# Reordering the GpSimd statistics of the first layer-norm pair: slot order, semaphore counts and one deferred slot

A Trainium2 kernel in raw Bass, reviewed for correctness before it was run.

## The reference

~~~python
import numpy as np
import jax
import jax.numpy as jnp
def _softmax(x, axis=-1):
    return jax.nn.softmax(x, axis=axis)
def _gelu(x):
    return jax.nn.gelu(x, approximate=True)
def _silu(x):
    return jax.nn.silu(x)
def _sigmoid(x):
    return jax.nn.sigmoid(x)
def _layernorm(x, axis=-1, eps=1e-05):
    m = jnp.mean(x, axis=axis, keepdims=True)
    v = jnp.var(x, axis=axis, keepdims=True)
    return (x - m) / jnp.sqrt(v + eps)
def _scatter_add(tgt, idx, src, axis=0):
    return tgt.at[idx].add(src)
def _segment_sum(src, seg, n):
    return jax.ops.segment_sum(src, seg, n)
kernel_name = 'mk_sandwich_d2_jaxref_r8_0720e9'
def setup_inputs(seed: int=0):
    np.random.seed(seed)
    _w = jnp.asarray
    def _L0_attn_setup():
        import jax, jax.numpy as jnp
        import numpy as np
        D_MODEL = 256
        N_HEADS = 16
        D_K = 128
        EPS = 1e-05
        ROPE_BASE = 10000.0
        def rope(x):
            b, s, h, d = x.shape
            d2 = d // 2
            theta = 1.0 / ROPE_BASE ** (jnp.arange(0, d, 2, dtype=jnp.float32) / d)
            pos = jnp.arange(s, dtype=jnp.float32)
            freqs = pos[:, None] * theta[None, :]
            freqs = jnp.concatenate([freqs, freqs], axis=-1)
            cos = jnp.cos(freqs)[None, :, None, :]
            sin = jnp.sin(freqs)[None, :, None, :]
            x_rot = jnp.concatenate([-x[..., d2:], x[..., :d2]], axis=-1)
            return x * cos + x_rot * sin
        key = jax.random.key(seed)
        ks = jax.random.split(key, 10)
        hd = N_HEADS * D_K
        def xavier(k, shape):
            fan_in, fan_out = (shape[1], shape[0])
            lim = np.sqrt(6.0 / (fan_in + fan_out))
            return jax.random.uniform(k, shape, jnp.float32, -lim, lim)
        return {'h': jax.random.normal(ks[0], (2, 256, D_MODEL), jnp.float32), 'wq': xavier(ks[1], (hd, D_MODEL)), 'bq': jnp.zeros((hd,), jnp.float32), 'wk': xavier(ks[2], (hd, D_MODEL)), 'bk': jnp.zeros((hd,), jnp.float32), 'wv': xavier(ks[3], (hd, D_MODEL)), 'bv': jnp.zeros((hd,), jnp.float32), 'wo': xavier(ks[4], (D_MODEL, hd)), 'bo': jnp.zeros((D_MODEL,), jnp.float32), 'ln_g': jnp.ones((D_MODEL,), jnp.float32), 'ln_b': jnp.zeros((D_MODEL,), jnp.float32)}
    _L0_attn_in = _L0_attn_setup()
    def _L0_ffn_setup():
        import jax, jax.numpy as jnp
        import numpy as np
        BLOCK_SIZE = 32
        HIDDEN_SIZE = 256
        MLP_DIM = 2048
        NVFP4_LUT = jnp.array([0.0, 0.5, 1.0, 1.5, 2.0, 3.0, 4.0, 6.0, 0.0, -0.5, -1.0, -1.5, -2.0, -3.0, -4.0, -6.0], dtype=jnp.float32)
        def dequant_nvfp4(W_packed, scales, block=BLOCK_SIZE):
            N = W_packed.shape[0]
            low = W_packed & 15
            high = W_packed >> 4 & 15
            idx = jnp.stack([low, high], axis=-1).reshape(N, -1)
            vals = NVFP4_LUT[idx]
            K = vals.shape[1]
            vals = vals.reshape(N, K // block, block) * scales[:, :, None]
            return vals.reshape(N, K)
        key = jax.random.key(seed)
        ks = jax.random.split(key, 7)
        x = jax.random.normal(ks[0], (4, 32, HIDDEN_SIZE), dtype=jnp.float32)
        gate_W_packed = jax.random.randint(ks[1], (MLP_DIM, HIDDEN_SIZE // 2), 0, 32, dtype=jnp.int32)
        gate_scales = jax.random.uniform(ks[2], (MLP_DIM, HIDDEN_SIZE // BLOCK_SIZE), dtype=jnp.float32) * 0.1 + 0.001
        up_W_packed = jax.random.randint(ks[3], (MLP_DIM, HIDDEN_SIZE // 2), 0, 32, dtype=jnp.int32)
        up_scales = jax.random.uniform(ks[4], (MLP_DIM, HIDDEN_SIZE // BLOCK_SIZE), dtype=jnp.float32) * 0.1 + 0.001
        down_W_packed = jax.random.randint(ks[5], (HIDDEN_SIZE, MLP_DIM // 2), 0, 32, dtype=jnp.int32)
        down_scales = jax.random.uniform(ks[6], (HIDDEN_SIZE, MLP_DIM // BLOCK_SIZE), dtype=jnp.float32) * 0.1 + 0.001
        return {'x': x, 'gate_W_packed': gate_W_packed, 'gate_scales': gate_scales, 'up_W_packed': up_W_packed, 'up_scales': up_scales, 'down_W_packed': down_W_packed, 'down_scales': down_scales}
    _L0_ffn_in = _L0_ffn_setup()
    def _L1_attn_setup():
        import jax, jax.numpy as jnp
        import numpy as np
        B, L, D, H = (4, 512, 256, 16)
        HD = D // H
        EPS = 1e-09
        def phi(x):
            return jax.nn.elu(x) + 1.0
        key = jax.random.key(seed)
        k1, k2, k3 = jax.random.split(key, 3)
        x = jax.random.normal(k1, (B, L, D), dtype=jnp.float32)
        W_qkv = jax.random.normal(k2, (3 * D, D), dtype=jnp.float32) * D ** (-0.5)
        W_out = jax.random.normal(k3, (D, D), dtype=jnp.float32) * D ** (-0.5)
        return {'x': x, 'W_qkv': W_qkv, 'W_out': W_out}
    _L1_attn_in = _L1_attn_setup()
    def _L1_ffn_setup():
        import jax, jax.numpy as jnp
        import numpy as np
        HIDDEN = 256
        INTER = 688
        LUT_SIZE = 16
        def _ghost_linear(x, idx, lut):
            w = lut[idx]
            return jnp.einsum('bsh,oh->bso', x, w)
        key = jax.random.key(seed)
        k_x, k_lut, k_g, k_u, k_d = jax.random.split(key, 5)
        x = jax.random.normal(k_x, (2, 512, HIDDEN), dtype=jnp.float32)
        lut = jax.random.normal(k_lut, (LUT_SIZE,), dtype=jnp.float32) * 0.02
        gate_idx = jax.random.randint(k_g, (INTER, HIDDEN), 0, LUT_SIZE, dtype=jnp.int32)
        up_idx = jax.random.randint(k_u, (INTER, HIDDEN), 0, LUT_SIZE, dtype=jnp.int32)
        down_idx = jax.random.randint(k_d, (HIDDEN, INTER), 0, LUT_SIZE, dtype=jnp.int32)
        return {'x': x, 'lut': lut, 'gate_idx': gate_idx, 'up_idx': up_idx, 'down_idx': down_idx}
    _L1_ffn_in = _L1_ffn_setup()
    _d = {'L0_attn_h': _L0_attn_in['h'], 'L0_attn_wq': _L0_attn_in['wq'], 'L0_attn_bq': _L0_attn_in['bq'], 'L0_attn_wk': _L0_attn_in['wk'], 'L0_attn_bk': _L0_attn_in['bk'], 'L0_attn_wv': _L0_attn_in['wv'], 'L0_attn_bv': _L0_attn_in['bv'], 'L0_attn_wo': _L0_attn_in['wo'], 'L0_attn_bo': _L0_attn_in['bo'], 'L0_attn_ln_g': _L0_attn_in['ln_g'], 'L0_attn_ln_b': _L0_attn_in['ln_b'], 'L0_ffn_gate_W_packed': _L0_ffn_in['gate_W_packed'], 'L0_ffn_gate_scales': _L0_ffn_in['gate_scales'], 'L0_ffn_up_W_packed': _L0_ffn_in['up_W_packed'], 'L0_ffn_up_scales': _L0_ffn_in['up_scales'], 'L0_ffn_down_W_packed': _L0_ffn_in['down_W_packed'], 'L0_ffn_down_scales': _L0_ffn_in['down_scales'], 'L1_attn_W_qkv': _L1_attn_in['W_qkv'], 'L1_attn_W_out': _L1_attn_in['W_out'], 'L1_ffn_lut': _L1_ffn_in['lut'], 'L1_ffn_gate_idx': _L1_ffn_in['gate_idx'], 'L1_ffn_up_idx': _L1_ffn_in['up_idx'], 'L1_ffn_down_idx': _L1_ffn_in['down_idx']}
    _x0 = _d['L0_attn_h']
    _d['L0_attn_h'] = jax.random.normal(jax.random.fold_in(jax.random.key(seed), 1), (2, 512, 256), dtype=_x0.dtype)
    del _x0
    return _d
def reference(L0_attn_h, L0_attn_wq, L0_attn_bq, L0_attn_wk, L0_attn_bk, L0_attn_wv, L0_attn_bv, L0_attn_wo, L0_attn_bo, L0_attn_ln_g, L0_attn_ln_b, L0_ffn_gate_W_packed, L0_ffn_gate_scales, L0_ffn_up_W_packed, L0_ffn_up_scales, L0_ffn_down_W_packed, L0_ffn_down_scales, L1_attn_W_qkv, L1_attn_W_out, L1_ffn_lut, L1_ffn_gate_idx, L1_ffn_up_idx, L1_ffn_down_idx):
    def _L0_attn_ref(h, wq, bq, wk, bk, wv, bv, wo, bo, ln_g, ln_b):
        import jax, jax.numpy as jnp
        import numpy as np
        D_MODEL = 256
        N_HEADS = 16
        D_K = 128
        EPS = 1e-05
        ROPE_BASE = 10000.0
        def rope(x):
            b, s, h, d = x.shape
            d2 = d // 2
            theta = 1.0 / ROPE_BASE ** (jnp.arange(0, d, 2, dtype=jnp.float32) / d)
            pos = jnp.arange(s, dtype=jnp.float32)
            freqs = pos[:, None] * theta[None, :]
            freqs = jnp.concatenate([freqs, freqs], axis=-1)
            cos = jnp.cos(freqs)[None, :, None, :]
            sin = jnp.sin(freqs)[None, :, None, :]
            x_rot = jnp.concatenate([-x[..., d2:], x[..., :d2]], axis=-1)
            return x * cos + x_rot * sin
        residual = h
        mu = jnp.mean(h, axis=-1, keepdims=True)
        var = jnp.mean(jnp.square(h - mu), axis=-1, keepdims=True)
        x = (h - mu) * jax.lax.rsqrt(var + EPS) * ln_g + ln_b
        b, s, _ = x.shape
        q = (x @ wq.T + bq).reshape(b, s, N_HEADS, D_K)
        k = (x @ wk.T + bk).reshape(b, s, N_HEADS, D_K)
        v = (x @ wv.T + bv).reshape(b, s, N_HEADS, D_K)
        q = rope(q)
        k = rope(k)
        scale = 1.0 / np.sqrt(D_K)
        attn = jnp.einsum('bihd,bjhd->bhij', q, k) * scale
        causal = jnp.triu(jnp.ones((s, s), dtype=bool), k=1)
        attn = jnp.where(causal[None, None], -jnp.inf, attn)
        attn = jax.nn.softmax(attn, axis=-1)
        o = jnp.einsum('bhij,bjhd->bihd', attn, v).reshape(b, s, N_HEADS * D_K)
        return o @ wo.T + bo + residual
    def _L0_ffn_ref(x, gate_W_packed, gate_scales, up_W_packed, up_scales, down_W_packed, down_scales):
        import jax, jax.numpy as jnp
        import numpy as np
        BLOCK_SIZE = 32
        HIDDEN_SIZE = 256
        MLP_DIM = 2048
        NVFP4_LUT = jnp.array([0.0, 0.5, 1.0, 1.5, 2.0, 3.0, 4.0, 6.0, 0.0, -0.5, -1.0, -1.5, -2.0, -3.0, -4.0, -6.0], dtype=jnp.float32)
        def dequant_nvfp4(W_packed, scales, block=BLOCK_SIZE):
            N = W_packed.shape[0]
            low = W_packed & 15
            high = W_packed >> 4 & 15
            idx = jnp.stack([low, high], axis=-1).reshape(N, -1)
            vals = NVFP4_LUT[idx]
            K = vals.shape[1]
            vals = vals.reshape(N, K // block, block) * scales[:, :, None]
            return vals.reshape(N, K)
        B, S, H = x.shape
        xt = x.reshape(B * S, H)
        Wg = dequant_nvfp4(gate_W_packed, gate_scales)
        Wu = dequant_nvfp4(up_W_packed, up_scales)
        Wd = dequant_nvfp4(down_W_packed, down_scales)
        gate = jnp.einsum('th,nh->tn', xt, Wg)
        up = jnp.einsum('th,nh->tn', xt, Wu)
        gelu = jnp.tanh(0.7978845608028654 * (gate + 0.044715 * gate ** 3)) * gate * 0.5 + gate * 0.5
        inter = gelu * up
        out = jnp.einsum('tn,hn->th', inter, Wd)
        return out.reshape(B, S, H)
    def _L1_attn_ref(x, W_qkv, W_out):
        import jax, jax.numpy as jnp
        import numpy as np
        B, L, D, H = (4, 512, 256, 16)
        HD = D // H
        EPS = 1e-09
        def phi(x):
            return jax.nn.elu(x) + 1.0
        b, l, d = x.shape
        qkv = x @ W_qkv.T
        q, k, v = jnp.split(qkv, 3, axis=-1)
        q = q.reshape(b, l, H, HD).transpose(0, 2, 1, 3)
        k = k.reshape(b, l, H, HD).transpose(0, 2, 1, 3)
        v = v.reshape(b, l, H, HD).transpose(0, 2, 1, 3)
        q = phi(q)
        k = phi(k)
        kv_cumsum = jnp.cumsum(k * v, axis=2)
        k_cumsum = jnp.cumsum(k, axis=2)
        out = q * kv_cumsum / (q * k_cumsum + EPS)
        out = out.transpose(0, 2, 1, 3).reshape(b, l, d)
        return out @ W_out.T * HD ** (-0.5)
    def _L1_ffn_ref(x, lut, gate_idx, up_idx, down_idx):
        import jax, jax.numpy as jnp
        import numpy as np
        HIDDEN = 256
        INTER = 688
        LUT_SIZE = 16
        def _ghost_linear(x, idx, lut):
            w = lut[idx]
            return jnp.einsum('bsh,oh->bso', x, w)
        gate = _ghost_linear(x, gate_idx, lut)
        up = _ghost_linear(x, up_idx, lut)
        h = jax.nn.silu(gate) * up
        return _ghost_linear(h, down_idx, lut)
    x = L0_attn_h
    x = x + _layernorm(_L0_attn_ref(_layernorm(x, axis=-1), L0_attn_wq, L0_attn_bq, L0_attn_wk, L0_attn_bk, L0_attn_wv, L0_attn_bv, L0_attn_wo, L0_attn_bo, L0_attn_ln_g, L0_attn_ln_b), axis=-1)
    x = x + _layernorm(_L0_ffn_ref(_layernorm(x, axis=-1), L0_ffn_gate_W_packed, L0_ffn_gate_scales, L0_ffn_up_W_packed, L0_ffn_up_scales, L0_ffn_down_W_packed, L0_ffn_down_scales), axis=-1)
    x = x + _layernorm(_L1_attn_ref(_layernorm(x, axis=-1), L1_attn_W_qkv, L1_attn_W_out), axis=-1)
    x = x + _layernorm(_L1_ffn_ref(_layernorm(x, axis=-1), L1_ffn_lut, L1_ffn_gate_idx, L1_ffn_up_idx, L1_ffn_down_idx), axis=-1)
    return x
_drawn_inputs = setup_inputs
def setup_inputs(seed=0):
    import zlib
    import numpy as np
    out = dict(_drawn_inputs(seed))
    spreads = {'L0_attn_bq': (0.0, 0.8),
     'L0_attn_bk': (0.0, 0.8),
     'L0_attn_bv': (0.0, 0.1),
     'L0_attn_bo': (0.0, 0.1),
     'L0_attn_ln_g': (1.0, 0.6),
     'L0_attn_ln_b': (0.0, 0.1)}
    factors = {'L0_attn_wq': 4.982, 'L0_attn_wk': 4.585}
    for name, (base, spread) in spreads.items():
        noise = np.random.default_rng([zlib.crc32(name.encode()), seed]).standard_normal(out[name].shape)
        drawn = base * np.exp(spread * noise) if base else spread * noise
        out[name] = jnp.asarray(drawn.astype(out[name].dtype))
    for name, factor in factors.items():
        out[name] = (out[name] * factor).astype(out[name].dtype)
    return out
~~~

## The kernel before

This version passed the check below.

Parts that the change does not touch are left out, as marked.

~~~python
from contextlib import ExitStack
import concourse.bass as bass
from concourse import mybir
ALU = mybir.AluOpType
ACT = mybir.ActivationFunctionType
AX_X = mybir.AxisListType.X
F32 = mybir.dt.float32
F16 = mybir.dt.float16
BF16 = mybir.dt.bfloat16
FP8 = mybir.dt.float8e4
I32 = mybir.dt.int32
U16 = mybir.dt.uint16
U8 = mybir.dt.uint8
P = 128
B, S, D = 2, 512, 256
TPB = S // P
KC = D // P
HEADS, DK = 16, 128
HD = HEADS * DK
LN_EPS = 1e-5
MASKED = -1e30
X_SCALE = 16.0
W_SCALE = 256.0
P_SCALE = 64.0
UNITS = B * HEADS
TRI = TPB * (TPB + 1) // 2
W_COLS = 1024
W_PIECES = HEADS + 2
GROUP = 6
LATE_LOWS = (4, 5, 7, 8, 10, 11, 13, 14, 16, 18, 20, 21)
LOWS_AT = {**{s: (s + 3,) for s in range(-1, GROUP - 3)}, **{s: (GROUP + i,) for i, s in enumerate(LATE_LOWS)}}
FIRST, OTHER = 1, 0
RESIDUAL_STEPS = (8, 9, 10, 11, 12, 13, 14, 15)
X0_NORM_AT = {6: (FIRST, "xa"), 11: (OTHER, "xa")}
BYTES_AT = (23, 24, 27, 28)
X0_TURN_AT = {0: 0, 1: 1}
LOW_HALVES_AT = {-1: ((), ((0, 1), (2, 0))), 0: (((1, 1),), ((3, 0),)), 1: (((2, 1),), ((4, 0),)), 2: (((3, 1),), ((5, 0),)),
                 3: (((4, 1),), ((5, 1),)), **{s: (((GROUP + i, 0),), ((GROUP + i, 1),)) for i, s in enumerate(LATE_LOWS)}}
LOW_HALVES = ((0, 0), (1, 0)) + tuple(p for parts in LOW_HALVES_AT.values() for part in parts for p in part)
FREED_AT = {1: (2,), 2: (3,), 3: (4,), 4: (5, 6), **{s: (GROUP + i,) for i, s in enumerate(LATE_LOWS) if i}}
DONE = GROUP + HEADS
POWER_AT = (DONE + 3, DONE + 7)
UNPACKED_AT = (DONE + 3, DONE + 7)
MLP = 2048
M_TILES = MLP // P
NIBBLES = 2
Q_BLOCK = 32
Q_ROWS = Q_BLOCK // NIBBLES
Q_COLS = 512
Q_PIECES = 3 * MLP // Q_COLS
UNPACK_AT = {2: 3, 4: 4, 7: 5}
SCALED_AT = {0: 4, 1: 5, 3: 6, 4: 7, 5: 8, 6: 9, 8: 10, 9: 11}
HIGH_AT = {0: 3, 1: 4, 2: 5, 4: 6, 5: 7, 6: 8, 7: 9, 9: 10, 10: 11}
ENTRIES_AT = {4: 0, 6: 2, 8: 4, 11: 6}
FP4_AS_FP8 = 64.0
DW = 1024
FT = D // P
ATT_SCALE = 16.0
CUM_EPS = 1e-9
OUT1_SCALE = (D // 16) ** -0.5
FFN_SCALE = 1 / W_SCALE
ATT1_SCALE = OUT1_SCALE / (ATT_SCALE * W_SCALE)
INTER = 688
I_TILES = -(-INTER // P)
LUT = 16
GU_COLS = KC * 2 * INTER
DOWN_COLS = I_TILES * D
HALF = P // 2
CHUNKS = tuple((c, min(512, GU_COLS - c)) for c in range(0, GU_COLS, 512)) + tuple(
    (GU_COLS + c, 512) for c in range(0, DOWN_COLS, 512))
PAIRS = len(CHUNKS)
LOOKUPS = 2 * PAIRS
HIT_AT = {12: 0, 13: 1, 14: 2, 15: 3, 16: 4, 18: 5, 20: 6, 25: 7, 28: 8}
LOOKED_UP_AT = {14: 0, 15: 1, 16: 2, 17: 3, 18: 4, 19: 5, 24: 6, 31: 7, 32: 8}
CODES_AT = {9: 0, 11: 1, 13: 2, 14: 3, 15: 4, 16: 5, 19: 6, 21: 7, 26: 8}
GATE_PAIRS = -(-GU_COLS // 512)
UNIT = S // 2
A_UNITS = 2 * B
ROWS_OF = ((0, TPB), (TPB, 2 * TPB), (TPB, TPB + 2), (TPB + 2, 2 * TPB))
RUN1, RUN2, RUN3, RUN4 = 0, M_TILES, B * M_TILES, B * M_TILES + I_TILES
RUN2_HALF = M_TILES // 2
RUN4_HALF = I_TILES // 2
EVENTS = ((0, 0, "y"), (0, 0, "x"), (0, 1, "y"), (0, 1, "x"), (1, 0, "y"), (1, 0, "x"), (1, 2, "y"), (1, 2, "x"),
          (2, 0, "y"), (2, 0, "x"), (1, 3, "y"), (1, 3, "x"), (2, 2, "y"), (2, 2, "x"), (2, 3, "y"), (2, 3, "x"),
          (3, 0, "y"), (3, 2, "y"), (3, 3, "y"))
SHIFTED = tuple(e for e in EVENTS if e[:2] in ((0, 0), (0, 1), (1, 0), (1, 2), (2, 0), (2, 2)))
COPIED = ((0, 0), (0, 1), (3, 0))
SUMS = ((0, 0), (0, 1), (1, 3), (3, 0), (2, 3), (3, 2), (3, 3))
ADDS = ((0, 1), (1, 0), (1, 2), (2, 0), (1, 3), (2, 2), (2, 3), (3, 0), (3, 2), (3, 3))
TURNS = ((0, 0), (0, 1), (1, 0), (1, 1))
HALF_TURNS = ((2, 0), (2, 1), (2, 2), (3, 0), (3, 1), (2, 3), (3, 2), (3, 3))
def sandwich(nc, x_in, per_head, bqT, bkT, bvT, bo, gT, bT, ropes, w1T, packed, scales, codes, lut, out):
    with ExitStack() as ctx:
        def sb(name, shape, dt):
            return ctx.enter_context(nc.sbuf_tensor(name, shape, dt))
        def sem(name):
            return ctx.enter_context(nc.semaphore(name))
        bank = [ctx.enter_context(nc.psum_tensor(f"bank{i}", [P, 512], F32)) for i in range(8)]
        acc_bank, row_bank, proj_bank, o_bank = bank[0:2], bank[2:6], bank[6], bank[7]
        S_bank, T_bank = row_bank[0:2], row_bank[2:4]
        x = sb("x", [P, B * TPB, D], F32)
        xa = sb("xa", [P, B * TPB, D], F32)
        nrm = sb("nrm", [P, B * TPB, D], F32)
        stats = sb("stats", [P, B * TPB, 6], F32)
        mv = sb("mv", [P, B * TPB, 2], F32)
        mv0 = sb("mv0", [P, TPB, 2], F32)
        std0 = sb("std0", [P, TPB], F32)
        less_mean0 = sb("less_mean0", [P, B, TPB], F32)
        square0 = sb("square0", [P, TPB], F32)
        var0 = sb("var0", [P, 4, TPB], F32)
        rstd0 = sb("rstd0", [P, 4, TPB], F32)
        shift0 = sb("shift0", [P, 4, TPB], F32)
        eps_twice = sb("eps_twice", [P, 1], F32)
        var_eps = sb("var_eps", [P, B * TPB], F32)
        minus_half = sb("minus_half", [P, B * TPB], F32)
        rstd = sb("rstd", [P, B * TPB], F32)
        shift = sb("shift", [P, B * TPB], F32)
        eps_ln = sb("eps_ln", [P, 1], F32)
        unread = sb("unread", [P, 1], F32)
        xT = sb("xT", [P, 2, S], F32)
        stage = sb("stage", [P, 4, W_COLS], F32)
        xTh = sb("xTh", [P, KC, B * S], F16)
# ... lines 123 to 255 left out
        d_rstd0 = sem("d_rstd0")
        a_mean0 = sem("a_mean0")
        a_square0 = sem("a_square0")
        g_var0 = sem("g_var0")
        g_norm0 = sem("g_norm0")
        g_mean0 = sem("g_mean0")
        d_qkl = sem("d_qkl")
# ... lines 263 to 319 left out
        def event(phase, part, what):
            return EVENTS.index((phase, part, what))
        def rows_of(part):
            return range(*ROWS_OF[part])
        def row_slice(part):
            return slice(*ROWS_OF[part])
        def y_halves(phase, part):
            passes = [e[:2] for e in SHIFTED if e[2] == "y"]
            return sum(len(rows_of(q)) // 2 for _, q in passes[:passes.index((phase, part))])
        def x_pass(phase, part):
            return [e[:2] for e in SHIFTED if e[2] == "x"].index((phase, part))
        def turn_bank(phase, b, c):
            return proj_bank if (phase, b) == (1, 0) else side_bank[c]
        def half_bank(phase, u):
            return side_bank[{(2, 1): 1, (3, 1): 1, (2, 3): 1}.get((phase, u), 0)]
        def half_turn(phase, u):
            return B * len(TURNS) + HALF_TURNS.index((phase, u))
        def qkv_bank(u, i):
            return side_bank[((0, 1, 0), (1, 0, 1), (1, 0, 1), (1, 0, 1))[u][i]]
# ... lines 339 to 353 left out
        STEPS = range(-2, UNITS + 2)
# ... lines 355 to 358 left out
        def halves_done(j, half):
            return LOW_HALVES.index((j, half)) + 1
        def lows_done(j):
            return max(halves_done(j, half) for half in range(2))
        def there(u):
            return 0 <= u < UNITS
        def head(u):
            if u < GROUP:
                return FIRST, u, u % 2
            if u < DONE:
                return OTHER, u - GROUP, u % 2
            return FIRST, u - HEADS, u % 2
        def place(b):
            return (FIRST, OTHER).index(b)
        def is_new(u):
            return u < GROUP or 2 * GROUP <= u < DONE
        @block.sync
        def _(sp):
# ... lines 377 to 389 left out
            def turn(u):
                b, h, p = head(u)
                for q in range(TPB):
                    sp.wait_ge(d_pl, TPB * u + q + 1)
                    if q == 0 and u >= 2:
                        sp.wait_ge(t_pv, u - 1)
                    sp.dma_start_transpose(
                        pT[:, p, 0:q + 1, :, q * P:(q + 1) * P].rearrange("p k i n -> p (k i) n"),
                        row_parts[q].rearrange("p k i n -> p (k i n)")).then_inc(s_pT[q], 16)
            for t in (0, 2):
                row = FIRST * TPB + t
                sp.dma_start(x[:, row, :], x_tok[:, row, :]).then_inc(s_first[t], 16)
            load_w(0)
            sp.dma_start(rope[:, :, :], ropes.rearrange("f p s -> p f s")).then_inc(s_rope, 16)
            for dst, src in ((bias_q, bqT), (bias_k, bkT), (bias_v, bvT)):
                sp.dma_start(dst[:, :], src).then_inc(s_small, 16)
            load_w(1)
            load_x(OTHER)
            load_w(2)
            load_w(3)
            sp.dma_start(bo_row[:, :], bo.partition_broadcast(P)).then_inc(s_bo, 16)
            for s in STEPS:
                if s == UNITS - 1:
                    load_fp4(4)
                    load_fp4(5)
                if s in (-1, 0):
                    load_w(5 + s)
                if there(s):
                    turn(s)
                for j in FREED_AT.get(s, ()):
                    if j + 4 < W_PIECES:
                        load_w(j + 4)
                if s == DONE:
                    sp.dma_start(lut_row[:, :], lut.partition_broadcast(P)).then_inc(s_lut, 16)
                    sp.wait_ge(d_wl, len(LOW_HALVES))
                    for j in range(4):
                        load_fp4(j)
            for j in range(6, Q_PIECES):
                load_fp4(j)
            sp.wait_ge(d_acc, B)
            sp.wait_ge(g_w32, 2 * NIBBLES)
            for s in range(LOOKUPS):
                if s >= 4:
                    sp.wait_ge(a_idx16, s // 2 - 1)
                c0, n, rows, _, _ = lookup(s)
                for h in range(2):
                    sp.dma_start(idx[h * HALF:(h + 1) * HALF, s % 4, 0:n], codes[rows, c0:c0 + n]).then_inc(s_idx[s % 4], 16)
            for part in (0, 2, 3):
                rows = row_slice(part)
                sp.wait_ge(d_x, ADDS.index((3, part)) + 1)
                sp.dma_start(out_tok[:, rows, :], x[:, rows, :]).then_inc(s_out, 16)
            sp.wait_ge(s_out, 16 * 3)
        @block.gpsimd
        def _(pool):
            pool.memset(identf[:, :], 0.0).then_inc(g_const, 1)
            pool.memset(identb[:, :], 0.0).then_inc(g_const, 1)
            pool.memset(maskb[:, :], 0.0).then_inc(g_const, 1)
            pool.memset(eps_ln[:, :], LN_EPS).then_inc(g_const, 1)
            pool.memset(minus_half[:, :], -0.5).then_inc(g_const, 1)
            pool.memset(zerob[:, :], 0.0).then_inc(g_const, 1)
            pool.memset(eps_twice[:, :], LN_EPS ** 2).then_inc(g_const, 1)
            pool.wait_ge(g_const, 7)
            for m in (identf, identb):
                pool.affine_select(out=m[:, :], in_=m[:, :], compare_op=ALU.not_equal, fill=1.0, base=0,
                                   pattern=[[-1, P]], channel_multiplier=1).then_inc(g_ident, 1)
            pool.affine_select(out=maskb[:, :], in_=maskb[:, :], compare_op=ALU.is_ge, fill=MASKED, base=0,
                               pattern=[[-1, P]], channel_multiplier=1).then_inc(g_ident, 1)
            pool.wait_ge(g_ident, 3)
            pool.tensor_tensor(twice[:, :], identf[:, 0:HALF], identf[:, HALF:P], ALU.add).then_inc(g_twice, 1)
            def residual(i):
                b = (FIRST, OTHER)[i // TPB]
                t = b * TPB + i % TPB
                pool.wait_ge(s_bo, 16)
                pool.wait_ge(a_xa, place(b) + 1)
                pool.wait_ge(d_part, 1)
                pool.tensor_tensor(xa[:, t, :], xa[:, t, :], bo_row[:, :], ALU.add).then_inc(g_res, 1)
            def rotate(u):
                b, h, p = head(u)
                low, high = slice(0, HALF), slice(HALF, P)
                cos_a, sin_a, cos_b, sin_b = (turned[:, p, i, :] for i in range(4))
                pool.wait_ge(d_rope, 2 * u + 2)
                if u > 1:
                    pool.wait_ge(g_qkl, 2 * u - 2)
                else:
                    pool.wait_ge(d_qkl, 2)
                    pool.wait_ge(g_norm0, 3)
                if u - 2 in RESIDUAL_STEPS:
                    pool.wait_ge(g_res, RESIDUAL_STEPS.index(u - 2) + 1)
                for w, part in enumerate((low, high)):
                    pool.tensor_tensor(rr[low, w, :], cos_a[part], sin_b[part], ALU.subtract)
                    pool.tensor_tensor(rr[high, w, :], cos_b[part], sin_a[part], ALU.add).then_inc(g_rot, 1)
            def low_qk(u):
                b, h, p = head(u)
                pool.wait_ge(g_rot, rotations(u, 1))
                for w in range(2):
                    pool.wait_ge(a_qkh, 2 * u + w + 1)
                    pool.tensor_tensor(qkl[:, p, w, :], rr[:, w, :], qkh[:, p, w, :], ALU.subtract).then_inc(g_qkl, 1)
            def norm0(i, b, var, scale, eps):
                n = 2 * (0, 0, 1, 2)[i]
                pool.tensor_scalar(var0[:, i, :], var, scale, eps, ALU.mult, ALU.add).then_inc(g_var0, 1)
                pool.wait_ge(g_var0, n + 1)
                pool.tensor_tensor(rstd0[:, i, :], var0[:, i, :], minus_half[:, 0:TPB], ALU.pow).then_inc(g_var0, 1)
                pool.wait_ge(g_var0, n + 2)
                pool.tensor_tensor(shift0[:, i, :], less_mean0[:, b, :], rstd0[:, i, :], ALU.mult).then_inc(g_norm0, 1)
            def norms0():
                pool.wait_ge(a_square0, 1)
                pool.wait_ge(a_mean0, 1)
                norm0(1, OTHER, square0[:, :], (1.0 + LN_EPS) / D, LN_EPS ** 2)
                norm0(2 + OTHER, OTHER, square0[:, :], 1.0 / D, LN_EPS)
                pool.wait_ge(d_var0, 1)
                pool.tensor_scalar(less_mean0[:, FIRST, :], mv0[:, :, 0], -1.0, None, ALU.mult).then_inc(g_mean0, 1)
                pool.wait_ge(g_mean0, 1)
                norm0(2 + FIRST, FIRST, mv0[:, :, 1], 1.0, LN_EPS)
            def step(s):
                if s == -1:
                    norms0()
                if there(s + 1) and s >= 0:
                    rotate(s + 1)
                    low_qk(s + 1)
                if s in RESIDUAL_STEPS:
                    residual(RESIDUAL_STEPS.index(s))
            def scaled(j):
                pool.wait_ge(d_bits, 2 * (j // 2) + 2)
                if j >= 3:
                    pool.wait_ge(d_fl, j - 2)
                for c in range(NIBBLES):
                    code = bits_of(j // 2)[:, c, j % 2, :].bitcast(FP8)
                    pool.tensor_tensor(w32[j % 3][:, c, :], code, scl[:, j % 4, :], ALU.mult).then_inc(g_w32, 1)
            def low_inter(n, rows=P):
                pool.wait_ge(a_ih, n + 1)
                pool.tensor_tensor(il[n % 2][0:rows, :], inter[0:rows, n % 2, :], ih[n % 2][0:rows, :],
                                   ALU.subtract).then_inc(g_il, 1)
            def weights_of(u):
                rows = phi[u % 2][:, 1, :]
                pool.wait_ge(d_ksum, u + 1)
                pool.wait_ge(d_phi, 2 * u + 2)
                if u:
                    pool.wait_ge(d_att, u)
                pool.tensor_tensor(den, rows, k_sum, ALU.mult).then_inc(g_den, 1)
                pool.wait_ge(d_cum, u + 1)
                pool.tensor_tensor(num, rows, kv_sum, ALU.mult).then_inc(g_num, 1)
            def rstd_of(phase, part, what):
                n, rows = event(phase, part, what), row_slice(part)
                scale = 1.0 if what == "x" or (phase, part) in COPIED else ATT1_SCALE if phase == 2 else FFN_SCALE
                pool.wait_ge(d_var, n + 1)
                pool.tensor_scalar(var_eps[:, rows], mv[:, rows, 1], LN_EPS / scale ** 2, None, ALU.add).then_inc(g_var, 1)
                pool.wait_ge(g_var, n + 1)
                pool.tensor_tensor(rstd[:, rows], var_eps[:, rows], minus_half[:, rows], ALU.pow).then_inc(g_rstd, 1)
                pool.wait_ge(g_rstd, n + 1)
            def low_att(u):
                pool.wait_ge(a_atth, u + 1)
                if u >= 2:
                    pool.wait_ge(t_out1, u - 1)
                pool.tensor_tensor(attl[u % 2], att, atth[u % 2], ALU.subtract).then_inc(g_attl, 1)
            for s in STEPS:
                step(s)
                if s in POWER_AT:
                    rstd_of(0, 0, "yx"[POWER_AT.index(s)])
            pool.wait_ge(g_qkl, 2 * (UNITS - 1))
            for j in range(4):
                scaled(j)
            for m in range(M_TILES):
                low_inter(m)
                if m == 2:
                    rstd_of(0, 1, "y")
                if m == 7:
                    rstd_of(0, 1, "x")
                if m in SCALED_AT:
                    scaled(SCALED_AT[m])
            for m in range(M_TILES):
                low_inter(RUN2 + m)
                if m == 0:
                    rstd_of(1, 0, "y")
                if m == 1:
                    rstd_of(1, 0, "x")
                if m == 5:
                    weights_of(0)
                if m == 7:
                    low_att(0)
                    weights_of(1)
                if m == 8:
                    rstd_of(1, 2, "y")
                    low_att(1)
                if m == 9:
                    rstd_of(1, 2, "x")
                if m == 10:
                    rstd_of(2, 0, "y")
                if m == 11:
                    rstd_of(2, 0, "x")
                if m == 14:
                    weights_of(2)
            for m in range(I_TILES):
                if m == 0:
                    low_att(2)
                low_inter(RUN3 + m, i_rows(m))
                if m == 0:
                    rstd_of(1, 3, "y")
                    rstd_of(1, 3, "x")
                if m == 1:
                    rstd_of(2, 2, "y")
                if m == 2:
                    rstd_of(2, 2, "x")
                if m == 3:
                    weights_of(3)
                if m == 5:
                    low_att(3)
            for m in range(I_TILES):
                low_inter(RUN4 + m)
                if m == 0:
                    rstd_of(2, 3, "y")
                    rstd_of(2, 3, "x")
                if m == 3:
                    rstd_of(3, 0, "y")
                if m == 4:
                    rstd_of(3, 2, "y")
            rstd_of(3, 3, "y")
        @block.scalar
        def _(act):
            for t in (1, 3):
                row = FIRST * TPB + t
                act.dma_start(x[:, row, :], x_tok[:, row, :]).then_inc(s_first[t], 16)
            for dst, src in ((ln_g, gT), (ln_b, bT)):
                act.dma_start(dst[:, :], src).then_inc(s_ln, 16)
            act.wait_ge(g_const, 7)
            def first_std0():
                act.wait_ge(d_var0, 1)
                act.activation(std0[:, :], mv0[:, :, 1], ACT.Sqrt, bias=eps_twice[:, 0:1], scale=1.0 + LN_EPS).then_inc(a_std0, 1)
            def other_spread0():
                tiles = range(OTHER * TPB, (OTHER + 1) * TPB)
                act.wait_ge(s_x[OTHER], 16)
                for t in tiles:
                    last = act.activation(xa[:, t, :], x[:, t, :], ACT.Identity, scale=-1.0 / D,
                                          accum_out=less_mean0[:, OTHER, t % TPB:t % TPB + 1])
                last.then_inc(a_mean0, 1)
                act.wait_ge(a_mean0, 1)
                for t in tiles:
                    last = act.activation(xa[:, t, :], x[:, t, :], ACT.Square, bias=less_mean0[:, OTHER, t % TPB:t % TPB + 1],
                                          accum_out=square0[:, t % TPB:t % TPB + 1])
                last.then_inc(a_square0, 1)
            def normal_x0(b, what):
                i = 1 if what == "nrm" else 2 + b
                dst, done = (nrm, a_nrm0) if what == "nrm" else (xa, a_xa)
                act.wait_ge(g_norm0, (1, 2, 3)[i - 1])
                for t in range(TPB):
                    last = act.activation(dst[:, b * TPB + t, :], x[:, b * TPB + t, :], ACT.Identity,
                                          scale=rstd0[:, i, t:t + 1], bias=shift0[:, i, t:t + 1])
                last.then_inc(done, 1)
            def normal(part, dst, src):
                return [act.activation(dst[i], src[i], ACT.Identity, scale=rstd[:, t:t + 1], bias=shift[:, t:t + 1])
                        for i, t in enumerate(rows_of(part))]
            def sums_of(phase, part):
                if (phase, part) in COPIED:
                    return [nrm[:, t, :] for t in rows_of(part)]
                if phase == 2:
                    return [side_bank[t // 2 % 2][:, t % 2 * D:t % 2 * D + D] for t in rows_of(part)]
                return [acc_bank[t // 2 % 2][:, t % 2 * D:t % 2 * D + D] for t in rows_of(part)]
            def normal_y(phase, part):
                act.wait_ge(d_shift, SHIFTED.index((phase, part, "y")) + 1)
                for i, last in enumerate(normal(part, [nrm[:, t, :] for t in rows_of(part)], sums_of(phase, part))):
                    if i % 2:
                        last.then_inc(a_y, 1)
            def normal_x(phase, part):
                act.wait_ge(d_shift, SHIFTED.index((phase, part, "x")) + 1)
                normal(part, [nrm[:, t, :] for t in rows_of(part)], [x[:, t, :] for t in rows_of(part)])[-1].then_inc(a_nrm, 1)
            def high_xT0(b, cs=range(KC)):
                for c in cs:
                    act.wait_ge(d_xT, place(b) * KC + c + 1)
                    act.activation(xTh[:, c, b * S:(b + 1) * S], xT[:, c, :], ACT.Copy).then_inc(a_xTh, 1)
            def high_w(j):
                act.wait_ge(s_w[j % 4], 16 * (j // 4 + 1))
                act.activation(w_high(j), stage[:, j % 4, :], ACT.Copy, scale=W_SCALE).then_inc(a_wh, 1)
            def table(func):
                act.activation(unread[:, :], eps_ln[:, :], func)
            table(ACT.Sqrt)
            first_std0()
            high_w(0)
            high_xT0(FIRST)
            high_w(1)
            other_spread0()
            def exp(u, q):
                b, h, p = head(u)
                row = row_bank[q][:, 0:(q + 1) * P]
                act.wait_ge(d_max, TPB * u + q + 1)
                act.activation(row, row, ACT.Exp, bias=nmax[:, p, q:q + 1],
                               accum_out=psum_row[:, p, q:q + 1]).then_inc(a_exp, 1)
            def high_p(u, q):
                b, h, p = head(u)
                if q == 0:
                    act.wait_ge(d_rinv, u + 1)
                    act.activation(rscaled[:, p, :], rinv[:, p, :], ACT.Copy, scale=P_SCALE).then_inc(a_rinv, 1)
                    act.wait_ge(a_rinv, u + 1)
                if u:
                    act.wait_ge(s_pT[q], 16 * u)
                act.activation(row_parts[q][:, :, 0, :], row_bank[q][:, 0:(q + 1) * P].rearrange("p (k n) -> p k n", n=P),
                               ACT.Copy, scale=rscaled[:, p, q:q + 1]).then_inc(a_ph, 1)
            def high_qk(u, w):
                b, h, p = head(u)
                if u == 0:
                    act.wait_ge(d_rot, w + 1)
                else:
                    act.wait_ge(g_rot, rotations(u, w))
                if u >= 2:
                    act.wait_ge(t_S, TPB * (u - 1))
                act.activation(qkh[:, p, w, :], rr[:, w, :], ACT.Copy).then_inc(a_qkh, 1)
            def high_v(u):
                b, h, p = head(u)
                act.wait_ge(t_v, u + 1)
                act.activation(vh[:, p, :], o_bank[:, :], ACT.Copy, scale=1 / (X_SCALE * W_SCALE)).then_inc(a_vh, 1)
            def high_o(u):
                b, h, p = head(u)
                act.wait_ge(t_pv, u + 1)
                if u >= 2:
                    act.wait_ge(t_op, u - 1)
                act.activation(oh[:, p, :], o_bank[:, :], ACT.Identity, bias=bias_v[:, h:h + 1]).then_inc(a_oh, 1)
            def step(s):
                if there(s - 2):
                    high_o(s - 2)
                if there(s):
                    for q in range(TPB):
                        exp(s, q)
                if there(s + 1):
                    high_qk(s + 1, 0)
                if there(s):
                    high_v(s)
                    for q in range(TPB):
                        if s == 0 and q == 2:
                            high_qk(s + 1, 1)
                        high_p(s, q)
                if there(s + 1) and s:
                    high_qk(s + 1, 1)
                if s == -1:
                    high_w(2)
                    table(ACT.Exp)
                    normal_x0(OTHER, "nrm")
                    high_w(3)
                if s >= 0:
# ... lines 726 to 729 left out
                if s in X0_TURN_AT:
                    high_xT0(OTHER, (X0_TURN_AT[s],))
                if s == DONE + 4:
                    normal_y(0, 0)
# ... lines 734 to 749 left out
            def high_xT(phase, b, cs=range(KC)):
                for c in cs:
                    act.wait_ge(t_xT, TURNS.index((phase, b)) * KC + c + 1)
                    act.activation(xTh[:, c, b * S:(b + 1) * S], turn_bank(phase, b, c)[:, :], ACT.Copy, scale=X_SCALE).then_inc(a_xTh, 1)
            def high_half(phase, u):
# ... lines 755 to 799 left out
            for s in STEPS:
# ... lines 801 to 803 left out
                if s in BYTES_AT:
                    to_bytes(BYTES_AT.index(s))
                if s == UNITS - 1:
                    high_xT(1, 0, (0,))
# ... lines 808 to 897 left out
        def _(dve):
# ... lines 899 to 930 left out
            def first_spread0():
                for t in range(TPB):
                    dve.wait_ge(s_first[t], 16)
                    last = dve.bn_stats(stats[:, FIRST * TPB + t, :], x[:, FIRST * TPB + t, :])
                last.then_inc(d_bn0, 1)
                dve.wait_ge(d_bn0, 1)
                for t in range(TPB):
                    last = dve.bn_aggr(mv0[:, t, :], stats[:, FIRST * TPB + t, :])
                last.then_inc(d_var0, 1)
            def first_norm():
# ... lines 941 to 943 left out
                for t in range(TPB):
                    row = FIRST * TPB + t
                    last = dve.tensor_scalar(nrm[:, row, :], x[:, row, :], mv0[:, t, 0:1], rstd0[:, 0, t:t + 1],
                                             ALU.subtract, ALU.mult)
                last.then_inc(d_nrm0, 1)
            def turned_x0(b, cs=range(KC)):
                for c in cs:
                    dve.wait_ge(t_xT, place(b) * KC + c + 1)
                    dve.tensor_scalar(xT[:, c, :], (acc_bank if b == OTHER else T_bank)[c][:, :], ln_g[:, c:c + 1], ln_b[:, c:c + 1],
                                      ALU.mult, ALU.add).then_inc(d_xT, 1)
            def low_xT0(b, cs=range(KC)):
# ... lines 955 to 972 left out
            dve.wait_ge(d_vec, 2)
            turned_x0(FIRST)
            low_xT0(FIRST)
            dve.wait_ge(s_small, 16 * 3)
            for v, scale in ((bias_v, P_SCALE), (bias_q, X_SCALE * W_SCALE), (bias_k, X_SCALE * W_SCALE)):
# ... lines 978 to 1045 left out
            def step(s):
# ... lines 1047 to 1071 left out
                if s in X0_TURN_AT:
                    turned_x0(OTHER, (X0_TURN_AT[s],))
                if s - 1 in X0_TURN_AT:
                    low_xT0(OTHER, (X0_TURN_AT[s - 1],))
                prepare(s, 1)
                if s == GROUP + 1:
                    dve.wait_ge(t_op, GROUP)
                    dve.wait_ge(a_xa, place(FIRST) + 1)
                    for t in rows_of(FIRST):
                        last = dve.scalar_tensor_tensor(out=xa[:, t, :], in0=row_tile(acc_bank, t), scalar=1 / (P_SCALE * W_SCALE),
                                                        in1=xa[:, t, :], op0=ALU.mult, op1=ALU.add)
# ... lines 1083 to 1103 left out
            def take_sums(phase, part, scale):
# ... lines 1105 to 1110 left out
                last.then_inc(d_acc, 1)
                dve.wait_ge(d_acc, SUMS.index((phase, part)) + 1)
            def joined(phase, part):
                rows = row_slice(part)
                dve.tensor_tensor(x[:, rows, :], x[:, rows, :], nrm[:, rows, :], ALU.add).then_inc(d_x, 1)
            def add(phase, part):
# ... lines 1117 to 1120 left out
                else:
                    normalised(part, row_tiles(nrm, part), block_out(phase, part)).then_inc(d_acc, 1)
                    dve.wait_ge(d_acc, SUMS.index((phase, part)) + 1)
                joined(phase, part)
            def added(phase, part):
                dve.wait_ge(a_y, y_halves(phase, part) + len(rows_of(part)) // 2)
                joined(phase, part)
            def spread_of_x(phase, part):
                dve.wait_ge(d_x, ADDS.index((phase, part)) + 1)
                spread_of(phase, part, "x", row_tiles(x, part))
            def norm(phase, part):
                dve.wait_ge(g_rstd, event(phase, part, "x") + 1)
                normalised(part, row_tiles(nrm, part), row_tiles(x, part)).then_inc(d_nrm, 1)
            def attention_sums(b):
                dve.wait_ge(t_op, UNITS if b == FIRST else DONE)
                dve.wait_ge(g_res, B * TPB)
                take_sums(0, b, 1 / (P_SCALE * W_SCALE))
# ... lines 1138 to 1142 left out
            def low_xT(phase, b, cs=range(KC)):
                for c in cs:
                    dve.wait_ge(a_xTh, TURNS.index((phase, b)) * KC + c + 1)
                    dve.scalar_tensor_tensor(out=xTl[:, c, b * S:(b + 1) * S], in0=turn_bank(phase, b, c)[:, :], scalar=X_SCALE,
                                             in1=xTh[:, c, b * S:(b + 1) * S],
# ... lines 1148 to 1388 left out
        def _(pe):
# ... lines 1390 to 1395 left out
            def turn_norm0(b, cs=range(KC)):
                if b == OTHER:
                    pe.wait_ge(a_nrm0, 1)
                else:
                    pe.wait_ge(d_nrm0, 1)
                for c in cs:
                    for t in range(TPB):
                        last = pe.transpose((acc_bank if b == OTHER else T_bank)[c][:, t * P:(t + 1) * P], nrm[:, b * TPB + t, c * P:(c + 1) * P],
                                            identf[:, :])
                    last.then_inc(t_xT, 1)
# ... lines 1406 to 1409 left out
            keep_warm(4)
            turn_norm0(FIRST)
            keep_warm(1)
            def scores(u, q):
# ... lines 1414 to 1479 left out
            def step(s):
# ... lines 1481 to 1487 left out
                if s == 0:
                    turn_norm0(OTHER)
                if s == GROUP + 2:
                    pe.wait_ge(d_part, 1)
# ... lines 1492 to 1496 left out
                if s == UNITS:
                    pe.wait_ge(d_xTl, TURNS.index((1, 0)) * KC + 1)
                    turn_norm(1, 0, even_odd, (1,))
                if s == UNITS + 1:
# ... lines 1501 to 1503 left out
                if s == UNITS:
                    pe.wait_ge(d_pl, TPB * UNITS)
                    pe.wait_ge(d_xTl, (TURNS.index((1, 0)) + 1) * KC)
                    gate_up(0, fp4_weights(0), whole, beside_first, 0, (0,))
                if there(s + 2):
# ... lines 1509 to 1708 left out
            for m in range(M_TILES):
                if m:
                    gate_up(RUN1 + m, fp4_weights(0), whole, beside_first, 2 * m)
                if m == 1:
                    pe.wait_ge(d_acc, SUMS.index((0, 1)) + 1)
                if m:
                    down(RUN1 + m - 1, fp4_weights(0), whole)
# ... lines 1716 to 1725 left out
            for m in range(I_TILES):
                gate_up(RUN3 + m, table_weights(0), i_rows, beside_third, 2 * m)
                if m == 1:
                    pe.wait_ge(a_y, y_halves(1, 2) + 1)
                    pe.wait_ge(d_acc, SUMS.index((1, 3)) + 1)
                down(RUN3 + m - 1, table_weights(0) if m else fp4_weights(1), i_rows if m else whole)
            turned_half(3, 2)
            for m in range(I_TILES):
# ... lines 1734 to 1736 left out
                if m == 1:
                    pe.wait_ge(d_acc, SUMS.index((3, 0)) + 1)
                down(RUN4 + m - 1, table_weights(m > 0), i_rows)
            last_down(RUN4 + I_TILES - 1, table_weights(1))
def kernel(**inputs):
# ... lines 1742 to 1783 left out
    args = [nc.dram_tensor(k, v.shape, mybir.dt.from_np(v.dtype), kind="ExternalInput").ap() for k, v in arrays.items()]
    args.append(nc.dram_tensor("out", (B, S, D), F32, kind="ExternalOutput").ap())
# ... lines 1786 to 1788 left out
~~~

## The change

The GpSimd engine derives three scale and shift sets for the opening layer norms. The change computes the set for the first batch as soon as its mean and variance exist, then the set the other batch needs for its first normalisation. The third set is needed only at step 11, so it moves out of the start-up path to step 2. A single tuple, `NORM0_ORDER`, now gives both the producer's internal counts and the count that ScalarE waits for.

~~~diff
--- before.py
+++ after.py
@@ -33,8 +33,9 @@
 RESIDUAL_STEPS = (8, 9, 10, 11, 12, 13, 14, 15)
 X0_NORM_AT = {6: (FIRST, "xa"), 11: (OTHER, "xa")}
 BYTES_AT = (23, 24, 27, 28)
 X0_TURN_AT = {0: 0, 1: 1}
+NORM0_ORDER = (2 + FIRST, 1, 2 + OTHER)
 LOW_HALVES_AT = {-1: ((), ((0, 1), (2, 0))), 0: (((1, 1),), ((3, 0),)), 1: (((2, 1),), ((4, 0),)), 2: (((3, 1),), ((5, 0),)),
                  3: (((4, 1),), ((5, 1),)), **{s: (((GROUP + i, 0),), ((GROUP + i, 1),)) for i, s in enumerate(LATE_LOWS)}}
 LOW_HALVES = ((0, 0), (1, 0)) + tuple(p for parts in LOW_HALVES_AT.values() for part in parts for p in part)
 FREED_AT = {1: (2,), 2: (3,), 3: (4,), 4: (5, 6), **{s: (GROUP + i,) for i, s in enumerate(LATE_LOWS) if i}}
@@ -471,9 +472,9 @@
                 if u > 1:
                     pool.wait_ge(g_qkl, 2 * u - 2)
                 else:
                     pool.wait_ge(d_qkl, 2)
-                    pool.wait_ge(g_norm0, 3)
+                    pool.wait_ge(g_norm0, 2)
                 if u - 2 in RESIDUAL_STEPS:
                     pool.wait_ge(g_res, RESIDUAL_STEPS.index(u - 2) + 1)
                 for w, part in enumerate((low, high)):
                     pool.tensor_tensor(rr[low, w, :], cos_a[part], sin_b[part], ALU.subtract)
@@ -484,26 +485,27 @@
                 for w in range(2):
                     pool.wait_ge(a_qkh, 2 * u + w + 1)
                     pool.tensor_tensor(qkl[:, p, w, :], rr[:, w, :], qkh[:, p, w, :], ALU.subtract).then_inc(g_qkl, 1)
             def norm0(i, b, var, scale, eps):
-                n = 2 * (0, 0, 1, 2)[i]
+                n = 2 * NORM0_ORDER.index(i)
                 pool.tensor_scalar(var0[:, i, :], var, scale, eps, ALU.mult, ALU.add).then_inc(g_var0, 1)
                 pool.wait_ge(g_var0, n + 1)
                 pool.tensor_tensor(rstd0[:, i, :], var0[:, i, :], minus_half[:, 0:TPB], ALU.pow).then_inc(g_var0, 1)
                 pool.wait_ge(g_var0, n + 2)
                 pool.tensor_tensor(shift0[:, i, :], less_mean0[:, b, :], rstd0[:, i, :], ALU.mult).then_inc(g_norm0, 1)
             def norms0():
-                pool.wait_ge(a_square0, 1)
-                pool.wait_ge(a_mean0, 1)
-                norm0(1, OTHER, square0[:, :], (1.0 + LN_EPS) / D, LN_EPS ** 2)
-                norm0(2 + OTHER, OTHER, square0[:, :], 1.0 / D, LN_EPS)
                 pool.wait_ge(d_var0, 1)
                 pool.tensor_scalar(less_mean0[:, FIRST, :], mv0[:, :, 0], -1.0, None, ALU.mult).then_inc(g_mean0, 1)
                 pool.wait_ge(g_mean0, 1)
                 norm0(2 + FIRST, FIRST, mv0[:, :, 1], 1.0, LN_EPS)
+                pool.wait_ge(a_mean0, 1)
+                pool.wait_ge(a_square0, 1)
+                norm0(1, OTHER, square0[:, :], (1.0 + LN_EPS) / D, LN_EPS ** 2)
             def step(s):
                 if s == -1:
                     norms0()
+                if s == 2:
+                    norm0(2 + OTHER, OTHER, square0[:, :], 1.0 / D, LN_EPS)
                 if there(s + 1) and s >= 0:
                     rotate(s + 1)
                     low_qk(s + 1)
                 if s in RESIDUAL_STEPS:
@@ -628,9 +630,9 @@
                 last.then_inc(a_square0, 1)
             def normal_x0(b, what):
                 i = 1 if what == "nrm" else 2 + b
                 dst, done = (nrm, a_nrm0) if what == "nrm" else (xa, a_xa)
-                act.wait_ge(g_norm0, (1, 2, 3)[i - 1])
+                act.wait_ge(g_norm0, NORM0_ORDER.index(i) + 1)
                 for t in range(TPB):
                     last = act.activation(dst[:, b * TPB + t, :], x[:, b * TPB + t, :], ACT.Identity,
                                           scale=rstd0[:, i, t:t + 1], bias=shift0[:, i, t:t + 1])
                 last.then_inc(done, 1)
~~~

## The check

The check is the build for the chip, then a run in the instruction-level simulator with its race detector on. The run must end, and the outputs must be finite and agree with the reference within bounds. The ways it can end:

A. it passes
B. a data race: two accesses to the same memory (SBUF, PSUM or DRAM) that nothing orders, a PSUM bank conflict among them
C. a semaphore race: a wait that different increments can meet, or an increment or clear that is not ordered with a wait and can change what the wait sees
D. deadlock or hang: instructions wait on each other for ever, whether the build finds the cycle, the simulator stops, or the run times out
E. NaN or inf turns up in an output or on the way
F. wrong values: finite, but they differ from the reference by more than the check allows
G. a read of memory that was never written or still holds another tile's data, or an access out of bounds
H. the build refuses the kernel: no space, an operand or instruction that the hardware rules do not allow, or a check of the builder such as low-precision accumulation
I. the chip stops the program with an error

## The review, before the run

**Slot numbers and counts.** `FIRST, OTHER = 1, 0`, so `NORM0_ORDER = (2 + FIRST, 1, 2 + OTHER)` is (3, 1, 2). It is defined after FIRST and OTHER. The calls on GpSimd run in this order:
- `norm0(3)` in `norms0`: `n` = 0, `g_var0` 1 and 2, `g_norm0` 1.
- `norm0(1)` in `norms0`: `n` = 2, `g_var0` 3 and 4, `g_norm0` 2.
- `norm0(2)` at `s == 2`: `n` = 4, `g_var0` 5 and 6, `g_norm0` 3.

Call order equals tuple order, so each wait on `n + 1` or `n + 2` needs its own increment. No earlier increment can satisfy it.

**Consumers on ScalarE.** `normal_x0` waits for `NORM0_ORDER.index(i) + 1`.
- OTHER "nrm" is i = 1 and waits for 2.
- FIRST "xa" at step 6 is i = 3 and waits for 1.
- OTHER "xa" at step 11 is i = 2 and waits for 3.

Each count covers the `shift0` write of its slot. The `rstd0` write comes before it, through `wait_ge(g_var0, n + 2)`. Slot 0 of `rstd0` still belongs to the separate path that uses `std0` and `first_norm`. GpSimd writes only slots 1 to 3.

**Inputs.** `norm0(3)` follows `wait_ge(d_var0, 1)`, and `less_mean0[:, FIRST, :]` is covered by `wait_ge(g_mean0, 1)`. `norm0(1)` follows both `a_mean0` and `a_square0`. The deferred `norm0(2)` has no wait on ScalarE of its own, but the same engine passed those two waits at s = -1. In the code shown, only `other_spread0` writes `square0` and the OTHER half of `less_mean0`, and it does so once.

**New overlap.** GpSimd may now write `less_mean0[:, FIRST, :]` while ScalarE accumulates into `less_mean0[:, OTHER, ...]`. With shape [P, B, TPB] in F32, these are bytes 16–31 and 0–15 of each partition, so they are disjoint. `mv0` is only read by several engines.

**Large buffers.** `other_spread0` leaves scratch results in the OTHER rows of `xa`. The write at step 11 is ordered after them through `a_square0` and the `g_norm0` chain. FIRST "xa" reads `x` rows already ordered by `d_var0`, which ScalarE waited for in `first_std0`. `a_xa` still rises FIRST and then OTHER, matching `place(b) + 1`.

**Deadlock.** `norms0` waits for the same three producers as before. `d_var0` comes from VectorE's start-up, and `a_mean0` and `a_square0` from ScalarE's start-up. All of them precede ScalarE's wait for `g_norm0` at s = -1. `rotate(1)` had waited for 3, which could no longer arrive because slot 2 now runs two steps later. The wait was lowered to 2, which is reachable. `norm0(2)` waits only on its own `g_var0`, so it adds no edge between engines. The wait for 3 at step 11 does not gate anything that GpSimd needs before s = 2.

**Least trusted place.** The `s == 2` call stands directly before `rotate(3)`. The older code has GpSimd finish `shift0`, the residual and `low_qk` before a rotation. Here the last `shift0` product may still be in flight, since `rotate(3)` waits only for `d_rope` 8 and `g_qkl` 4. The Trainium skill's GPSIMD Engine Reference says consecutive Pool instructions are not a barrier between its cores, so any shared bytes would matter. There are none: the product touches `less_mean0`, `rstd0[:, 2]` and `shift0[:, 2]`, while the rotation reads `turned` and writes `rr`. The reuse of `rr` is still ordered by `g_qkl`. The low half of a rotation carries no increment and relies on the following high half, but that was already so.

**Numerics.** Scales, epsilons and slot contents are unchanged: `(1.0 + LN_EPS) / D` with `LN_EPS ** 2` for slot 1, and `1.0 / D` with `LN_EPS` for slot 2. Shapes and dtypes are the same, and every slot is written before it is read.

Chances: A 83%, B 7%, C 2%, D 3%, E 1%, F 2%, G 1%, H 1%, I 0%.

Forecast: A

## The result

The version failed with a data race.

~~~text
RaceCondition: Serialization hazard (Pool instruction with Q7 core 4 writing SBUF partitions 64-79 then Pool instruction with Q7 core 0 writing SBUF partitions 64-79): the earlier instruction is Pool instruction #38 and engine Pool is only synchronized with Pool instructions through #37 when the current instruction issues; two Q7 cores both reading, or both writing, the same 16 SBUF partitions at the same time can corrupt data and hang the Pool engine (seen on trn2 hardware). Make the Pool engine wait for the earlier instruction's completion before it issues the current one.
Earlier instruction:
I-534 :  PL TensorTensor wait:S[g_var0]>=6 out=[dt.float32@shift0_set+8:[[16, 128], [1, 4]]] in=[dt.float32@less_mean0_set:[[8, 128], [1, 4]], dt.float32@rstd0_set+8:[[16, 128], [1, 4]]] op=AluOpType.mult  update:S[g_norm0]++1
Current instruction:
I-538 :  PL TensorTensor out=[dt.float32@rr_set+65536:[[1024, 64], [1, 512]]] in=[dt.float32@turned_set+3072:[[4096, 64], [1, 512]], dt.float32@turned_set+2560:[[4096, 64], [1, 512]]] op=AluOpType.add  update:S[g_rot]++1
~~~

## The repair

A later version passed the same check. Against the failing version:

~~~diff
--- before.py
+++ after.py
@@ -499,18 +499,19 @@
                 norm0(2 + FIRST, FIRST, mv0[:, :, 1], 1.0, LN_EPS)
                 pool.wait_ge(a_mean0, 1)
                 pool.wait_ge(a_square0, 1)
                 norm0(1, OTHER, square0[:, :], (1.0 + LN_EPS) / D, LN_EPS ** 2)
             def step(s):
                 if s == -1:
                     norms0()
                 if s == 2:
                     norm0(2 + OTHER, OTHER, square0[:, :], 1.0 / D, LN_EPS)
+                    pool.wait_ge(g_norm0, 3)
                 if there(s + 1) and s >= 0:
                     rotate(s + 1)
                     low_qk(s + 1)
                 if s in RESIDUAL_STEPS:
                     residual(RESIDUAL_STEPS.index(s))
             def scaled(j):
                 pool.wait_ge(d_bits, 2 * (j // 2) + 2)
                 if j >= 3:
                     pool.wait_ge(d_fl, j - 2)
~~~

## Why

**The fault.** The first `add` of `rotate(3)` can start while the deferred shift product of `norm0(2 + OTHER, ...)` is still running on other Q7 cores. Both are Pool instructions, and no wait between them covers the earlier one.

**Identifying the pair.**
- The earlier instruction writes `shift0_set+8`. Rows of `shift0` are 4 × TPB = 16 elements, so +8 is slot 2, which is `2 + OTHER`. Its operand `less_mean0_set` at offset 0 is the OTHER half. It waits for `g_var0` 6, which is `n + 2` with `n` = 4, so it is the last line of the `norm0` call at `s == 2`.
- The current instruction writes `rr_set+65536`. Rows of `rr` are 1024 elements, so this is partition 64, w = 0: `rr[high, 0, :]`. Its inputs lie at 3072 = 2048 + 2 × 512 and 2560 = 2048 + 512, which are `cos_b` and `sin_a` with p = 1 on partitions 0–63. At `s == 2` the call is `rotate(3)`, and head 3 has p = 1.

**Why they collide.** The shift product covers 128 partitions, so core 4 writes 64–79. The `add` reads partitions 0–63 and writes 64–127, and the message has core 0 writing 64–79. The two outputs are different tensors. The rule in the message concerns two cores both reading, or both writing, the same 16 partitions at once, whatever the bytes.

**Why nothing orders them.** `pool.wait_ge(g_var0, n + 2)` covers the `pow` before the product, which fits "only synchronized with Pool instructions through #37". `rotate(3)` then waits for two counts:
- `d_rope` is raised by another engine, and no printed line ties it to the product.
- `g_qkl` 4 is reached by `low_qk(1)` and `low_qk(2)`, both of which stand before the product in Pool's code.

The `g_res` wait does not apply, because u − 2 = 1 is not in `RESIDUAL_STEPS`.

**What the change removed.** Before it, all the `norm0` calls came at s = −1, and `rotate(1)` held `pool.wait_ge(g_norm0, 3)`, so every shift product had finished before the first Pool rotation. Once the third product moved to `s == 2`, that 3 could not be kept: Pool would wait at s = 0 for its own later instruction. Lowering it to 2 is right for the two products left in `norms0`. The guard for the third was dropped and not moved with it.

**The repair.** The one added line, `pool.wait_ge(g_norm0, 3)`, follows the deferred call. `g_norm0` gets three increments in all, the third on completion of the reported product, so Pool cannot issue `rotate(3)` before it. The producer stands just above on the same engine, so the wait adds no cycle. This is real ordering and not mere silence, and the version with it passed. `NORM0_ORDER`, the ScalarE counts and the lowered 2 stayed as they were; they are not part of the fault.

**Not settled.** The message gives core 0 for this instruction without stating how cores are assigned when input and output start on different partitions. Counting cores from the operand's start fits the unguarded sequence inside `rotate`, which passed, but this is an inference.

## On a chip

The tool's message says that this overlap "can corrupt data and hang the Pool engine (seen on trn2 hardware)", so harm on a chip is possible when the timing allows it; this version was not run on one. The Trainium skill's GPSIMD Engine Reference supports the premise that one Pool instruction does not hold back the next across cores, but the hazard it describes is a stale read; the case of two writers rests on the message alone.

## The review in hindsight

The review named the exact place, the product in front of `rotate(3)`, and saw that the `g_qkl` 4 that `rotate(3)` waits for does not cover it. It then closed the suspicion with "so any shared bytes would matter. There are none". That assumed the only Pool hazard is shared data, and it never set the partitions of the rotation's input and output side by side.

The code gave two signs. `rr[high, w, :], cos_b[part]` with `part` = low reads 0–63 and writes 64–127, so its cores do not match those of a 128-partition instruction. And `rotate` held waits for `g_norm0` 3 and `g_res`, although it reads nothing that `norm0` or `residual` writes. A wait with no data behind it may guard something else.

The review noticed that habit ("The older code has GpSimd finish") but took the lowered wait only as a cure for a hang: "The wait was lowered to 2, which is reachable". It did not ask what the old 3 had protected. The cited page describes only the stale read, so the rule on two writers could not be read from it; the guards could be read from the code. The slot counts, the ScalarE waits and the deadlock analysis were right.

## What to carry to other kernels

When a change moves a GpSimd instruction, list the Pool instructions that now follow it up to the next wait on its completion, and compare partitions as well as bytes. An instruction whose output starts on another partition than its input, or than the previous instruction's output, can put a different Q7 core on partitions that the previous instruction is still writing; the message names two readers as well. If a wait is lowered because its producer moved, find out what the old count protected, above all when the waiter does not read that producer's data, and put the same guard behind the moved instruction.
